# A change to a kernel

A Trainium2 kernel in Tile for eight cores. Each change is traced through the code before it is run; then its result is given, and at the end why.

## The reference

~~~python
import numpy as np
import jax
import jax.numpy as jnp
def _softmax(x, axis=-1):
    return jax.nn.softmax(x, axis=axis)
def _gelu(x):
    return jax.nn.gelu(x, approximate=True)
def _silu(x):
    return jax.nn.silu(x)
def _sigmoid(x):
    return jax.nn.sigmoid(x)
def _layernorm(x, axis=-1, eps=1e-5):
    m = jnp.mean(x, axis=axis, keepdims=True)
    v = jnp.var(x, axis=axis, keepdims=True)
    return (x - m) / jnp.sqrt(v + eps)
def _scatter_add(tgt, idx, src, axis=0):
    return tgt.at[idx].add(src)
def _segment_sum(src, seg, n):
    return jax.ops.segment_sum(src, seg, n)
kernel_name = 'mk_conv_preact_d1_conv_nchw128_9bf02f'
def setup_float32(seed: int = 0):
    np.random.seed(seed)
    _w = jnp.asarray
    def _rec_inputs():
        import jax
        import jax.numpy as jnp
        _gk = jax.random.key(0)
        x = -0.000296 + 1 * jax.random.normal(jax.random.fold_in(_gk, 1), (160, 128, 32, 32), jnp.float32)
        return x
    x = _rec_inputs()
    def _L0_conv_setup():
        import jax, jax.numpy as jnp
        import numpy as np
        N = 5
        IN_CH = 128
        OUT_CH = 128
        K = 3
        STRIDE = 1
        PAD = 1
        RES_DENOS = (3.0, 5.0)
        def _ste_floor(v):
            return v + jax.lax.stop_gradient(jnp.floor(v) - v)
        key = jax.random.key(0)
        kx, ku = jax.random.split(key)
        D = IN_CH * OUT_CH * K * K
        x = jax.random.normal(kx, (160, IN_CH, 32, 32), dtype=jnp.float32)
        U = jax.random.normal(ku, (N, D), dtype=jnp.float32) * jnp.sqrt(2.0 / D).astype(jnp.float32)
        return {'x': x, 'U': U}
    _L0_conv_all = _L0_conv_setup()
    _L0_conv_in = {k: v for k, v in _L0_conv_all.items() if k in ('U', )}
    del _L0_conv_all
    return {
        "x": x,
        "L0_conv_U": _L0_conv_in["U"],
    }
def reference_float32(x, L0_conv_U):
    import jax
    import jax.numpy as jnp
    def _L0_conv_ref(x, U):
        import jax, jax.numpy as jnp
        import numpy as np
        N = 5
        IN_CH = 128
        OUT_CH = 128
        K = 3
        STRIDE = 1
        PAD = 1
        RES_DENOS = (3.0, 5.0)
        def _ste_floor(v):
            return v + jax.lax.stop_gradient(jnp.floor(v) - v)
        beta = jnp.max(U)
        alpha = jnp.min(U)
        s1 = (beta - alpha) / RES_DENOS[0]
        v1 = s1 * _ste_floor(U / s1)
        s2 = s1 / RES_DENOS[1]
        v2 = s2 * _ste_floor((U - v1) / s2)
        w = (v1 + v2).reshape(OUT_CH * N, IN_CH, K, K)
        B, C, H, W = x.shape
        xb = x.reshape(B // N, N * C, H, W)
        act = jax.lax.conv_general_dilated(xb, w, window_strides=(STRIDE, STRIDE), padding=[(PAD, PAD), (PAD, PAD)], dimension_numbers=('NCHW', 'OIHW', 'NCHW'), feature_group_count=N)
        b2, c2, h2, w2 = act.shape
        return act.reshape(b2 * N, c2 // N, h2, w2)
    def _gn(v, G=32, eps=1e-5):
        B_, C_, H_, W_ = v.shape
        g = v.reshape(B_, G, C_ // G, H_, W_)
        m = jnp.mean(g, axis=(2, 3, 4), keepdims=True)
        s = jnp.var(g, axis=(2, 3, 4), keepdims=True)
        return ((g - m) / jnp.sqrt(s + eps)).reshape(v.shape)
    def _ln_c(v, eps=1e-6):
        m = jnp.mean(v, axis=1, keepdims=True)
        s = jnp.var(v, axis=1, keepdims=True)
        return (v - m) / jnp.sqrt(s + eps)
    def _ln_t(v, eps=1e-5):
        m = jnp.mean(v, axis=-1, keepdims=True)
        s = jnp.var(v, axis=-1, keepdims=True)
        return (v - m) / jnp.sqrt(s + eps)
    def _to_tokens(v):
        B_, C_, H_, W_ = v.shape
        return v.reshape(B_, C_, H_ * W_).transpose(0, 2, 1)
    def _from_tokens(t, like):
        B_, C_, H_, W_ = like.shape
        return t.transpose(0, 2, 1).reshape(B_, C_, H_, W_)
    x = x + _L0_conv_ref(_gn(x), L0_conv_U)
    return x
def setup_inputs():
    return {k: jnp.asarray(v).astype(jnp.bfloat16) for k, v in setup_float32(0).items()}
def reference(**inputs):
    out = reference_float32(**{k: v.astype(jnp.float32) for k, v in inputs.items()})
    return jax.tree.map(lambda v: v.astype(jnp.bfloat16), out)
~~~

## The kernel

This version passes the check below.

~~~python
import concourse.bass as bass
import concourse.tile as tile
from concourse import mybir
from concourse.libnrt import get_dma_mask_from_physical, logical_to_physical_core_id, PhysicalAddress
from concourse.masks import make_identity
BF = mybir.dt.bfloat16
F32 = mybir.dt.float32
ET = mybir.EngineType
ALU = mybir.AluOpType
ACTF = mybir.ActivationFunctionType
AX = mybir.AxisListType
N_ARMS = 256
COUNTS = (4, 4, 4, 4, 5)
PAIR = 2
SLOTS = 4
MAGIC = 1.5 * 2.0**23
def input_shard_spec():
    return {}
def positions():
    return [(s, p) for s in range(5) for p in range(COUNTS[s])]
def image_of(rank, s, p):
    shared = 7 * COUNTS[s]
    if rank == 0:
        q = shared + p
    else:
        q = 7 * p + rank - 1
    if q >= 32 or (rank == 0 and p >= 32 - shared):
        return None
    return 5 * q + s
def messages():
    n = len(positions())
    groups, j = [], 0
    while j < n:
        k = min(PAIR, n - j)
        groups.append(list(range(j, j + k)))
        j += k
    return groups
def kernel(tc, ins, outs):
    nc = tc.nc
    x_d = ins["x"].rearrange("b c h w -> c b (h w)")
    u_d = ins["L0_conv_U"].rearrange("n (o k) -> n o k", o=128)
    out_d = outs[0].rearrange("b c h w -> c b (h w)")
    pos = positions()
    msgs = messages()
    n_pos = len(pos)
    with (
        tc.sbuf_pool(name="keep", bufs=1) as keep,
        tc.sbuf_pool(name="work", bufs=3) as work,
        tc.psum_pool(name="ps_t", bufs=3) as ps_t,
        tc.psum_pool(name="ps_c", bufs=4) as ps_c,
        tc.psum_pool(name="ps_s", bufs=1) as ps_s,
    ):
        recv = {
            (r, k): keep.tile([128, PAIR, 1024], BF, name=f"recv_{r}_{k}")
            for r in range(1, 8)
            for k in range(SLOTS)
        }
        xt = [keep.tile([128, len(g), 1024], BF, name=f"x_{m}") for m, g in enumerate(msgs)]
        where = {j: (m, i) for m, g in enumerate(msgs) for i, j in enumerate(g)}
        ut = [keep.tile([128, 1152], BF, name=f"u_{s}") for s in range(5)]
        wt = [keep.tile([128, 9, 128], BF, name=f"w_{s}") for s in range(5)]
        xp = [keep.tile([128, 34, 34], BF, name=f"xp_{i}") for i in range(4)]
        with tc.collective(
            replica_groups=[list(range(8))],
            shared_outs=[t[:] for t in recv.values()],
            sems=8 * SLOTS,
        ) as cc:
            arrived = {(r, k): cc.sems[(r - 1) * SLOTS + k] for r, k in recv}
            ack = cc.sems[7 * SLOTS :]
            for s in range(5):
                (nc.sync if s % 2 == 0 else nc.scalar).dma_start(out=ut[s][:], in_=u_d[s])
            ident = keep.tile([128, 128], BF, name="ident")
            make_identity(nc, ident[:])
            ones2 = keep.tile([2, 128], BF, name="ones2")
            nc.vector.memset(ones2[:], 1.0)
            half = keep.tile([128, 1], F32, name="half")
            nc.vector.memset(half[:], -0.5 + 2.0**-20)
            eps = keep.tile([128, 1], F32, name="eps")
            nc.vector.memset(eps[:], 1e-5)
            gmask = keep.tile([128, 128], F32, name="gmask")
            nc.vector.memset(gmask[:], 0.25)
            g3 = gmask[:].rearrange("p (g k) -> p g k", k=4)
            nc.gpsimd.affine_select(
                out=g3, in_=g3, pattern=[[-4, 32], [0, 4]], compare_op=ALU.is_ge,
                fill=0.0, base=0, channel_multiplier=1,
            )
            nc.gpsimd.affine_select(
                out=g3, in_=g3, pattern=[[4, 32], [0, 4]], compare_op=ALU.is_ge,
                fill=0.0, base=3, channel_multiplier=-1,
            )
            for t in xp:
                nc.gpsimd.memset(t[:], 0.0)
            for m, g in enumerate(msgs):
                for i, j in enumerate(g):
                    if any(image_of(r, *pos[j]) is None for r in range(8)):
                        nc.gpsimd.memset(xt[m][:, i, :], 0.0)
            for arm in tc.SwitchCoreId([ET.SP], n=N_ARMS):
                r = arm.logical % 8
                for j, (s, p) in enumerate(pos):
                    b = image_of(r, s, p)
                    if b is not None:
                        m, i = where[j]
                        nc.sync.dma_start(out=xt[m][:, i, :], in_=x_d[:, b, :])
            mx = keep.tile([128, 1152], BF, name="mx")
            mn = keep.tile([128, 1152], BF, name="mn")
            for eng, dst, op in ((nc.vector, mx, ALU.max), (nc.vector, mn, ALU.min)):
                eng.tensor_tensor(out=dst[:], in0=ut[0][:], in1=ut[1][:], op=op)
                for s in range(2, 5):
                    eng.tensor_tensor(out=dst[:], in0=dst[:], in1=ut[s][:], op=op)
            mm = keep.tile([128, 2], BF, name="mm")
            nc.vector.tensor_reduce(out=mm[:, 0:1], in_=mx[:], axis=AX.X, op=ALU.max)
            nc.vector.tensor_reduce(out=mm[:, 1:2], in_=mn[:], axis=AX.X, op=ALU.min, negate=True)
            pt = ps_s.tile([2, 128], F32, name="pt")
            nc.tensor.matmul(pt[:], lhsT=mm[:], rhs=ident[:], start=True, stop=True)
            rm = keep.tile([2, 1], BF, name="rm")
            nc.vector.tensor_reduce(out=rm[:], in_=pt[:], axis=AX.X, op=ALU.max)
            pr = ps_s.tile([128, 1], F32, name="pt")
            nc.tensor.matmul(pr[:], lhsT=ones2[:], rhs=rm[:], start=True, stop=True)
            s2 = keep.tile([128, 1], F32, name="s2")
            nc.vector.tensor_scalar(out=s2[:], in0=pr[:], scalar1=1.0 / 15.0, scalar2=None, op0=ALU.mult)
            inv = keep.tile([128, 1], F32, name="inv")
            nc.vector.reciprocal(out=inv[:], in_=s2[:])
            def weights(s):
                u3 = ut[s][:].rearrange("p (i t) -> p i t", t=9)
                for b in range(3):
                    pw = ps_t.tile([128, 3, 128], F32, name="pw")
                    for t in range(3):
                        nc.tensor.matmul(pw[:, t, :], lhsT=u3[:, :, 3 * b + t], rhs=ident[:], start=True, stop=True)
                    tf = work.tile([128, 3, 128], F32, name="tf")
                    nc.scalar.activation(out=tf[:], in_=pw[:], func=ACTF.Identity, bias=half[:], scale=inv[:])
                    nc.vector.tensor_scalar(
                        out=wt[s][:, 3 * b : 3 * b + 3, :], in0=tf[:], scalar1=MAGIC, scalar2=-MAGIC,
                        op0=ALU.add, op1=ALU.add,
                    )
            def stats(js):
                n = len(js)
                mv = work.tile([128, n, 2], F32, name="mv")
                for i, j in enumerate(js):
                    st = work.tile([128, 2, 6], F32, name="st")
                    m, k = where[j]
                    for h in range(2):
                        nc.vector.bn_stats(out=st[:, h, :], in_=xt[m][:, k, 512 * h : 512 * h + 512])
                    nc.vector.bn_aggr(out=mv[:, i, :], in_=st[:])
                sq = work.tile([128, n], F32, name="sq")
                nc.vector.tensor_tensor(out=sq[:], in0=mv[:, :, 0], in1=mv[:, :, 0], op=ALU.mult)
                nc.vector.tensor_tensor(out=mv[:, :, 1], in0=mv[:, :, 1], in1=sq[:], op=ALU.add)
                pg = ps_s.tile([128, n, 2], F32, name="pt")
                nc.tensor.matmul(pg[:], lhsT=gmask[:], rhs=mv[:], start=True, stop=True)
                gm = work.tile([128, n, 2], F32, name="gm")
                nc.vector.tensor_copy(out=gm[:], in_=pg[:])
                var = work.tile([128, n], F32, name="var")
                nc.vector.tensor_tensor(out=var[:], in0=gm[:, :, 0], in1=gm[:, :, 0], op=ALU.mult)
                nc.vector.tensor_tensor(out=var[:], in0=gm[:, :, 1], in1=var[:], op=ALU.subtract)
                rstd = work.tile([128, n], F32, name="rstd")
                nc.scalar.activation(out=var[:], in_=var[:], func=ACTF.Sqrt, bias=eps[:])
                nc.vector.reciprocal(out=rstd[:], in_=var[:])
                nb = work.tile([128, n], F32, name="nb")
                nc.vector.scalar_tensor_tensor(
                    out=nb[:], in0=gm[:, :, 0], scalar=-1.0, in1=rstd[:], op0=ALU.mult, op1=ALU.mult
                )
                return [(rstd[:, i : i + 1], nb[:, i : i + 1]) for i in range(n)]
            def conv(j, rstd, nb):
                s, _ = pos[j]
                m, k = where[j]
                xi = xt[m][:, k, :]
                pad = xp[j % len(xp)]
                nc.scalar.activation(
                    out=pad[:, 1:33, 1:33], in_=xi.rearrange("p (h w) -> p h w", w=32),
                    func=ACTF.Identity, bias=nb, scale=rstd,
                )
                for h in range(2):
                    ps = ps_c.tile([128, 512], F32, name="ps")
                    for t in range(9):
                        dy, dx = divmod(t, 3)
                        nc.tensor.matmul(
                            ps[:].rearrange("p (h w) -> p h w", w=32), lhsT=wt[s][:, t, :],
                            rhs=pad[:, 16 * h + dy : 16 * h + dy + 16, dx : dx + 32],
                            start=t == 0, stop=t == 8,
                        )
                    half_x = xi[:, 512 * h : 512 * h + 512]
                    nc.vector.scalar_tensor_tensor(
                        out=half_x, in0=ps[:], scalar=s2[:], in1=half_x, op0=ALU.mult, op1=ALU.add
                    )
            done = 0
            batches = [[0], [1, 2, 3]]
            j = 4
            while j < n_pos:
                k = min(4, n_pos - j)
                batches.append(list(range(j, j + k)))
                j += k
            ready_sets = set()
            for js in batches:
                norm = stats(js)
                for j, (a, b) in zip(js, norm):
                    if pos[j][0] not in ready_sets:
                        ready_sets.add(pos[j][0])
                        weights(pos[j][0])
                    conv(j, a, b)
            def images(r, m):
                return [image_of(r, *pos[j]) for j in msgs[m]]
            for arm in tc.SwitchCoreId([ET.Pool, ET.SP], n=N_ARMS):
                me = arm.logical % 8
                chip = arm.logical - me
                phys = lambda rank: PhysicalAddress.from_phys(
                    logical_to_physical_core_id(chip + rank, arm.node_id_4), node_id=arm.node_id_4
                )
                if me:
                    to = phys(0)
                    mask = get_dma_mask_from_physical(arm.pa.phys, to.phys)
                    for m in range(len(msgs)):
                        n = sum(b is not None for b in images(me, m))
                        if not n:
                            continue
                        if m >= SLOTS:
                            cc.wait_inc(ack[m % SLOTS], 1, block_collective=True)
                        k = m % SLOTS
                        cc.remote_dma(
                            recv[me, k][:, :n, :], xt[m][:, :n, :], remote_sem=arrived[me, k],
                            pid=to.pnc, routing_id=to.rid, dma_engine_mask=mask,
                        )
                else:
                    cc.wait_entry_barrier(synchronizes=[recv[1, 0][:]])
                    for m in range(len(msgs)):
                        for i, b in enumerate(images(0, m)):
                            if b is not None:
                                nc.sync.dma_start(out=out_d[:, b, :], in_=xt[m][:, i, :])
                        for r in range(1, 8):
                            bs = [b for b in images(r, m) if b is not None]
                            if not bs:
                                continue
                            k = m % SLOTS
                            frm = phys(r)
                            mask = get_dma_mask_from_physical(frm.phys, arm.pa.phys)
                            cc.wait_inc(arrived[r, k], mask.bit_count(), acquire=[recv[r, k][:]])
                            for i, b in enumerate(bs):
                                nc.sync.dma_start(out=out_d[:, b, :], in_=recv[r, k][:, i, :])
                            later = m + SLOTS
                            if later < len(msgs) and any(b is not None for b in images(r, later)):
                                back = get_dma_mask_from_physical(arm.pa.phys, frm.phys)
                                cc.remote_sem_update(
                                    ack[k], pid=frm.pnc, routing_id=frm.rid,
                                    dma_engine_mask=back & -back, release=[recv[r, k][:]],
                                )
~~~

## The check

Each version is built for the chip and then run in the instruction-level simulator with its race detector on. The run must end, and the outputs must be finite and agree with the reference within bounds. A version can fail by a data race, a semaphore race, a deadlock, NaN or inf, wrong values, a read of memory that it has not written, or a refusal by the build. The simulator fills memory that was never written with NaN and refuses most reads of bytes that still belong to an earlier tile. Tile gives a tile its slot at its first write; tiles of one tag take their slots in the order in which the code first writes them, while other ready work may be reordered; a deadlock over slots is found when the kernel is built.

## Change 1, to the kernel above

~~~diff
--- before.py
+++ after.py
@@ -10,67 +10,83 @@
 ACTF = mybir.ActivationFunctionType
 AX = mybir.AxisListType
 N_ARMS = 256
-COUNTS = (4, 4, 4, 4, 5)
-PAIR = 2
+COUNTS = (4, 4, 4, 5, 5)
 SLOTS = 4
 MAGIC = 1.5 * 2.0**23
+N_WARM = 24
 def input_shard_spec():
     return {}
-def positions():
-    return [(s, p) for s in range(5) for p in range(COUNTS[s])]
-def image_of(rank, s, p):
+POS = [(s, p) for s in range(5) for p in range(COUNTS[s])]
+FIRST = [sum(COUNTS[:s]) for s in range(5)]
+N_POS = len(POS)
+MSGS = [[0], [0], [1]] + [[j, j + 1] for j in range(2, N_POS, 2)]
+def image_of(rank, j):
+    s, p = POS[j]
     shared = 7 * COUNTS[s]
-    if rank == 0:
-        q = shared + p
-    else:
-        q = 7 * p + rank - 1
-    if q >= 32 or (rank == 0 and p >= 32 - shared):
+    q = shared + p if rank == 0 else 7 * p + rank - 1
+    if q >= 32:
         return None
     return 5 * q + s
-def messages():
-    n = len(positions())
-    groups, j = [], 0
-    while j < n:
-        k = min(PAIR, n - j)
-        groups.append(list(range(j, j + k)))
-        j += k
-    return groups
 def kernel(tc, ins, outs):
     nc = tc.nc
     x_d = ins["x"].rearrange("b c h w -> c b (h w)")
     u_d = ins["L0_conv_U"].rearrange("n (o k) -> n o k", o=128)
     out_d = outs[0].rearrange("b c h w -> c b (h w)")
-    pos = positions()
-    msgs = messages()
-    n_pos = len(pos)
     with (
         tc.sbuf_pool(name="keep", bufs=1) as keep,
         tc.sbuf_pool(name="work", bufs=3) as work,
         tc.psum_pool(name="ps_t", bufs=3) as ps_t,
         tc.psum_pool(name="ps_c", bufs=4) as ps_c,
         tc.psum_pool(name="ps_s", bufs=1) as ps_s,
+        tc.manual_schedule(engines={ET.PE, ET.Activation, ET.DVE, ET.SP, ET.Pool}),
     ):
         recv = {
-            (r, k): keep.tile([128, PAIR, 1024], BF, name=f"recv_{r}_{k}")
+            (r, k): keep.tile([128, 2, 1024], BF, name=f"recv_{r}_{k}")
             for r in range(1, 8)
             for k in range(SLOTS)
         }
-        xt = [keep.tile([128, len(g), 1024], BF, name=f"x_{m}") for m, g in enumerate(msgs)]
-        where = {j: (m, i) for m, g in enumerate(msgs) for i, j in enumerate(g)}
+        xt = []
+        for m, g in enumerate(MSGS):
+            shape = [128, 512] if m < 2 else [128, len(g) * 1024]
+            xt.append(keep.tile(shape, BF, name=f"x_{m}"))
+        def half_of(j, h):
+            if j == 0:
+                return xt[h][:, :]
+            m = 2 if j == 1 else 3 + (j - 2) // 2
+            k = 0 if j == 1 else (j - 2) % 2
+            return xt[m][:, 1024 * k + 512 * h : 1024 * k + 512 * h + 512]
+        def whole(j):
+            m = 2 if j == 1 else 3 + (j - 2) // 2
+            k = 0 if j == 1 else (j - 2) % 2
+            return xt[m][:, 1024 * k : 1024 * k + 1024]
         ut = [keep.tile([128, 1152], BF, name=f"u_{s}") for s in range(5)]
         wt = [keep.tile([128, 9, 128], BF, name=f"w_{s}") for s in range(5)]
         xp = [keep.tile([128, 34, 34], BF, name=f"xp_{i}") for i in range(4)]
         with tc.collective(
             replica_groups=[list(range(8))],
             shared_outs=[t[:] for t in recv.values()],
-            sems=8 * SLOTS,
+            sems=7 * SLOTS + 2,
         ) as cc:
             arrived = {(r, k): cc.sems[(r - 1) * SLOTS + k] for r, k in recv}
             ack = cc.sems[7 * SLOTS :]
-            for s in range(5):
-                (nc.sync if s % 2 == 0 else nc.scalar).dma_start(out=ut[s][:], in_=u_d[s])
-            ident = keep.tile([128, 128], BF, name="ident")
-            make_identity(nc, ident[:])
+            def load(j):
+                for arm in tc.SwitchCoreId([ET.SP], n=N_ARMS):
+                    for i in j:
+                        b = image_of(arm.logical % 8, i)
+                        if b is None:
+                            continue
+                        if i == 0:
+                            for h in range(2):
+                                nc.sync.dma_start(out=half_of(0, h), in_=x_d[:, b, 512 * h : 512 * h + 512])
+                        else:
+                            nc.sync.dma_start(out=whole(i), in_=x_d[:, b, :])
+            nc.sync.dma_start(out=ut[0][:], in_=u_d[0])
+            nc.scalar.dma_start(out=ut[1][:], in_=u_d[1])
+            nc.scalar.dma_start(out=ut[2][:], in_=u_d[2])
+            nc.scalar.dma_start(out=ut[4][:], in_=u_d[4])
+            nc.sync.dma_start(out=ut[3][:], in_=u_d[3])
+            warm = keep.tile([128, 512], BF, name="warm")
+            nc.vector.memset(warm[:], 0.0)
             ones2 = keep.tile([2, 128], BF, name="ones2")
             nc.vector.memset(ones2[:], 1.0)
             half = keep.tile([128, 1], F32, name="half")
@@ -79,6 +95,8 @@
             nc.vector.memset(eps[:], 1e-5)
             gmask = keep.tile([128, 128], F32, name="gmask")
             nc.vector.memset(gmask[:], 0.25)
+            ident = keep.tile([128, 128], BF, name="ident")
+            make_identity(nc, ident[:])
             g3 = gmask[:].rearrange("p (g k) -> p g k", k=4)
             nc.gpsimd.affine_select(
                 out=g3, in_=g3, pattern=[[-4, 32], [0, 4]], compare_op=ALU.is_ge,
@@ -90,85 +108,157 @@
             )
             for t in xp:
                 nc.gpsimd.memset(t[:], 0.0)
-            for m, g in enumerate(msgs):
-                for i, j in enumerate(g):
-                    if any(image_of(r, *pos[j]) is None for r in range(8)):
-                        nc.gpsimd.memset(xt[m][:, i, :], 0.0)
-            for arm in tc.SwitchCoreId([ET.SP], n=N_ARMS):
-                r = arm.logical % 8
-                for j, (s, p) in enumerate(pos):
-                    b = image_of(r, s, p)
-                    if b is not None:
-                        m, i = where[j]
-                        nc.sync.dma_start(out=xt[m][:, i, :], in_=x_d[:, b, :])
+            for j in range(N_POS):
+                if any(image_of(r, j) is None for r in range(8)):
+                    nc.gpsimd.memset(whole(j), 0.0)
+            root = keep.tile([128, 1], F32, name="root")
+            nc.scalar.activation(out=root[:], in_=eps[:], func=ACTF.Sqrt)
+            load(range(N_POS))
+            u3 = [u[:].rearrange("p (i t) -> p i t", t=9) for u in ut]
+            stage = {}
+            def w_turn(s, c):
+                pw = ps_t.tile([128, 3, 128], F32, name="pw")
+                for t in range(3):
+                    nc.tensor.matmul(pw[:, t, :], lhsT=u3[s][:, :, 3 * c + t], rhs=ident[:], start=True, stop=True)
+                stage[s, c] = pw
+            def w_scale(s, c):
+                tf = work.tile([128, 3, 128], F32, name="tf")
+                pw = stage.pop((s, c))
+                nc.scalar.activation(out=tf[:], in_=pw[:], func=ACTF.Identity, bias=half[:], scale=inv[:])
+                stage[s, c] = tf
+            def w_round(s, c):
+                tf = stage.pop((s, c))
+                nc.vector.tensor_scalar(
+                    out=wt[s][:, 3 * c : 3 * c + 3, :], in0=tf[:], scalar1=MAGIC, scalar2=-MAGIC,
+                    op0=ALU.add, op1=ALU.add,
+                )
+            def bn(j, mv, i):
+                st = work.tile([128, 2, 6], F32, name="st")
+                for h in range(2):
+                    nc.vector.bn_stats(out=st[:, h, :], in_=half_of(j, h))
+                nc.vector.bn_aggr(out=mv[:, i, :], in_=st[:])
+            def second_moment(mv, n):
+                sq = work.tile([128, n], F32, name="sq")
+                nc.vector.tensor_tensor(out=sq[:], in0=mv[:, :, 0], in1=mv[:, :, 0], op=ALU.mult)
+                nc.vector.tensor_tensor(out=mv[:, :, 1], in0=mv[:, :, 1], in1=sq[:], op=ALU.add)
+            def spread(mvs, n):
+                pg = ps_s.tile([128, n, 2], F32, name="pt")
+                for i, mv in enumerate(mvs):
+                    nc.tensor.matmul(pg[:], lhsT=gmask[:], rhs=mv[:], start=i == 0, stop=i == len(mvs) - 1)
+                return pg
+            def norm_of(pg, n):
+                gm = work.tile([128, n, 2], F32, name="gm")
+                nc.vector.tensor_copy(out=gm[:], in_=pg[:])
+                var = work.tile([128, n], F32, name="var")
+                nc.vector.tensor_tensor(out=var[:], in0=gm[:, :, 0], in1=gm[:, :, 0], op=ALU.mult)
+                nc.vector.tensor_tensor(out=var[:], in0=gm[:, :, 1], in1=var[:], op=ALU.subtract)
+                nc.vector.tensor_scalar(out=var[:], in0=var[:], scalar1=0.0, scalar2=None, op0=ALU.max)
+                std = work.tile([128, n], F32, name="std")
+                nc.scalar.activation(out=std[:], in_=var[:], func=ACTF.Sqrt, bias=eps[:])
+                rstd = work.tile([128, n], F32, name="rstd")
+                nc.vector.reciprocal(out=rstd[:], in_=std[:])
+                nb = work.tile([128, n], F32, name="nb")
+                nc.vector.scalar_tensor_tensor(
+                    out=nb[:], in0=gm[:, :, 0], scalar=-1.0, in1=rstd[:], op0=ALU.mult, op1=ALU.mult
+                )
+                return [(rstd[:, i : i + 1], nb[:, i : i + 1]) for i in range(n)]
+            def normalise(j, ab):
+                pad = xp[j % len(xp)]
+                if j == 0:
+                    for h in range(2):
+                        nc.scalar.activation(
+                            out=pad[:, 1 + 16 * h : 17 + 16 * h, 1:33],
+                            in_=half_of(0, h).rearrange("p (h w) -> p h w", w=32),
+                            func=ACTF.Identity, bias=ab[1], scale=ab[0],
+                        )
+                else:
+                    nc.scalar.activation(
+                        out=pad[:, 1:33, 1:33], in_=whole(j).rearrange("p (h w) -> p h w", w=32),
+                        func=ACTF.Identity, bias=ab[1], scale=ab[0],
+                    )
+            for i in range(N_WARM):
+                pd = ps_c.tile([128, 512], F32, name="ps")
+                nc.tensor.matmul(pd[:], lhsT=warm[:, :128], rhs=warm[:], start=True, stop=True)
+            for c in range(3):
+                w_turn(0, c)
             mx = keep.tile([128, 1152], BF, name="mx")
             mn = keep.tile([128, 1152], BF, name="mn")
-            for eng, dst, op in ((nc.vector, mx, ALU.max), (nc.vector, mn, ALU.min)):
-                eng.tensor_tensor(out=dst[:], in0=ut[0][:], in1=ut[1][:], op=op)
-                for s in range(2, 5):
-                    eng.tensor_tensor(out=dst[:], in0=dst[:], in1=ut[s][:], op=op)
+            for s in range(1, 5):
+                for dst, op in ((mx, ALU.max), (mn, ALU.min)):
+                    a = ut[0] if s == 1 else dst
+                    nc.vector.tensor_tensor(out=dst[:], in0=a[:], in1=ut[s][:], op=op)
+            for n in (576, 288):
+                for dst, op in ((mx, ALU.max), (mn, ALU.min)):
+                    nc.vector.tensor_tensor(out=dst[:, :n], in0=dst[:, :n], in1=dst[:, n : 2 * n], op=op)
             mm = keep.tile([128, 2], BF, name="mm")
-            nc.vector.tensor_reduce(out=mm[:, 0:1], in_=mx[:], axis=AX.X, op=ALU.max)
-            nc.vector.tensor_reduce(out=mm[:, 1:2], in_=mn[:], axis=AX.X, op=ALU.min, negate=True)
-            pt = ps_s.tile([2, 128], F32, name="pt")
+            nc.vector.tensor_reduce(out=mm[:, 0:1], in_=mx[:, :288], axis=AX.X, op=ALU.max)
+            nc.vector.tensor_reduce(out=mm[:, 1:2], in_=mn[:, :288], axis=AX.X, op=ALU.min, negate=True)
+            junk = keep.tile([128, 512], BF, name="junk")
+            mv0 = []
+            for h in range(2):
+                mv = keep.tile([128, 1, 2], F32, name=f"mv0_{h}")
+                nc.scalar.activation(
+                    out=junk[:], in_=half_of(0, h), func=ACTF.Identity, scale=1.0 / 1024, accum_out=mv[:, 0, 0:1]
+                )
+                nc.scalar.activation(
+                    out=junk[:], in_=half_of(0, h), func=ACTF.Square, scale=1.0 / 32, accum_out=mv[:, 0, 1:2]
+                )
+                mv0.append(mv)
+            pg = spread(mv0, 1)
+            pt = ps_c.tile([2, 128], F32, name="ps")
             nc.tensor.matmul(pt[:], lhsT=mm[:], rhs=ident[:], start=True, stop=True)
+            norm = {0: norm_of(pg, 1)[0]}
+            normalise(0, norm[0])
             rm = keep.tile([2, 1], BF, name="rm")
             nc.vector.tensor_reduce(out=rm[:], in_=pt[:], axis=AX.X, op=ALU.max)
-            pr = ps_s.tile([128, 1], F32, name="pt")
+            pr = ps_c.tile([128, 1], F32, name="ps")
             nc.tensor.matmul(pr[:], lhsT=ones2[:], rhs=rm[:], start=True, stop=True)
             s2 = keep.tile([128, 1], F32, name="s2")
             nc.vector.tensor_scalar(out=s2[:], in0=pr[:], scalar1=1.0 / 15.0, scalar2=None, op0=ALU.mult)
             inv = keep.tile([128, 1], F32, name="inv")
             nc.vector.reciprocal(out=inv[:], in_=s2[:])
-            def weights(s):
-                u3 = ut[s][:].rearrange("p (i t) -> p i t", t=9)
-                for b in range(3):
-                    pw = ps_t.tile([128, 3, 128], F32, name="pw")
-                    for t in range(3):
-                        nc.tensor.matmul(pw[:, t, :], lhsT=u3[:, :, 3 * b + t], rhs=ident[:], start=True, stop=True)
-                    tf = work.tile([128, 3, 128], F32, name="tf")
-                    nc.scalar.activation(out=tf[:], in_=pw[:], func=ACTF.Identity, bias=half[:], scale=inv[:])
-                    nc.vector.tensor_scalar(
-                        out=wt[s][:, 3 * b : 3 * b + 3, :], in0=tf[:], scalar1=MAGIC, scalar2=-MAGIC,
-                        op0=ALU.add, op1=ALU.add,
-                    )
-            def stats(js):
-                n = len(js)
-                mv = work.tile([128, n, 2], F32, name="mv")
-                for i, j in enumerate(js):
-                    st = work.tile([128, 2, 6], F32, name="st")
-                    m, k = where[j]
-                    for h in range(2):
-                        nc.vector.bn_stats(out=st[:, h, :], in_=xt[m][:, k, 512 * h : 512 * h + 512])
-                    nc.vector.bn_aggr(out=mv[:, i, :], in_=st[:])
-                sq = work.tile([128, n], F32, name="sq")
-                nc.vector.tensor_tensor(out=sq[:], in0=mv[:, :, 0], in1=mv[:, :, 0], op=ALU.mult)
-                nc.vector.tensor_tensor(out=mv[:, :, 1], in0=mv[:, :, 1], in1=sq[:], op=ALU.add)
-                pg = ps_s.tile([128, n, 2], F32, name="pt")
-                nc.tensor.matmul(pg[:], lhsT=gmask[:], rhs=mv[:], start=True, stop=True)
-                gm = work.tile([128, n, 2], F32, name="gm")
-                nc.vector.tensor_copy(out=gm[:], in_=pg[:])
-                var = work.tile([128, n], F32, name="var")
-                nc.vector.tensor_tensor(out=var[:], in0=gm[:, :, 0], in1=gm[:, :, 0], op=ALU.mult)
-                nc.vector.tensor_tensor(out=var[:], in0=gm[:, :, 1], in1=var[:], op=ALU.subtract)
-                rstd = work.tile([128, n], F32, name="rstd")
-                nc.scalar.activation(out=var[:], in_=var[:], func=ACTF.Sqrt, bias=eps[:])
-                nc.vector.reciprocal(out=rstd[:], in_=var[:])
-                nb = work.tile([128, n], F32, name="nb")
-                nc.vector.scalar_tensor_tensor(
-                    out=nb[:], in0=gm[:, :, 0], scalar=-1.0, in1=rstd[:], op0=ALU.mult, op1=ALU.mult
-                )
-                return [(rstd[:, i : i + 1], nb[:, i : i + 1]) for i in range(n)]
-            def conv(j, rstd, nb):
-                s, _ = pos[j]
-                m, k = where[j]
-                xi = xt[m][:, k, :]
+            for c in range(3):
+                w_scale(0, c)
+                w_round(0, c)
+            steps = [[] for _ in range(2 * N_POS)]
+            box = {}
+            def later(k, f, *a):
+                steps[k].append(lambda: f(*a))
+            def bn_into(key, js, i):
+                if i == 0:
+                    box[key] = work.tile([128, len(js), 2], F32, name="mv")
+                bn(js[i], box[key], i)
+                if i == len(js) - 1:
+                    second_moment(box[key], len(js))
+            def finish(key, js):
+                pg = spread([box[key]], len(js))
+                for j, ab in zip(js, norm_of(pg, len(js))):
+                    norm[j] = ab
+            def norm_late(j):
+                normalise(j, norm[j])
+            later(0, bn_into, "one", [1], 0)
+            later(1, finish, "one", [1])
+            later(1, norm_late, 1)
+            for n in range((N_POS - 2) // 2):
+                a, b = 2 * n + 2, 2 * n + 3
+                k = 4 * n if n else 1
+                later(k, bn_into, n, [a, b], 0)
+                later(k + 1, bn_into, n, [a, b], 1)
+                later(k + 2, finish, n, [a, b])
+                later(k + 2, norm_late, a)
+                later(4 * n + 3 if n else 4, norm_late, b)
+            for s in range(1, 5):
+                for c in range(3):
+                    k = 2 * FIRST[s] - 6 + c
+                    later(k, w_turn, s, c)
+                    later(k, w_scale, s, c)
+                    later(k + 1, w_round, s, c)
+            for j in range(N_POS):
+                s, _ = POS[j]
                 pad = xp[j % len(xp)]
-                nc.scalar.activation(
-                    out=pad[:, 1:33, 1:33], in_=xi.rearrange("p (h w) -> p h w", w=32),
-                    func=ACTF.Identity, bias=nb, scale=rstd,
-                )
                 for h in range(2):
+                    for f in steps[2 * j + h]:
+                        f()
                     ps = ps_c.tile([128, 512], F32, name="ps")
                     for t in range(9):
                         dy, dx = divmod(t, 3)
@@ -177,27 +267,28 @@
                             rhs=pad[:, 16 * h + dy : 16 * h + dy + 16, dx : dx + 32],
                             start=t == 0, stop=t == 8,
                         )
-                    half_x = xi[:, 512 * h : 512 * h + 512]
+                    half_x = half_of(j, h)
                     nc.vector.scalar_tensor_tensor(
                         out=half_x, in0=ps[:], scalar=s2[:], in1=half_x, op0=ALU.mult, op1=ALU.add
                     )
-            done = 0
-            batches = [[0], [1, 2, 3]]
-            j = 4
-            while j < n_pos:
-                k = min(4, n_pos - j)
-                batches.append(list(range(j, j + k)))
-                j += k
-            ready_sets = set()
-            for js in batches:
-                norm = stats(js)
-                for j, (a, b) in zip(js, norm):
-                    if pos[j][0] not in ready_sets:
-                        ready_sets.add(pos[j][0])
-                        weights(pos[j][0])
-                    conv(j, a, b)
+            def store(src, bs, m):
+                if m < 2:
+                    nc.sync.dma_start(out=out_d[:, bs[0], 512 * m : 512 * m + 512], in_=src)
+                elif len(bs) == 2 and (bs[1] - bs[0]) > 0 and m > 2:
+                    step = bs[1] - bs[0]
+                    nc.sync.dma_start(
+                        out=out_d[:, bs[0] : bs[1] + 1 : step, :], in_=src.rearrange("p (k n) -> p k n", k=2)
+                    )
+                else:
+                    for i, b in enumerate(bs):
+                        nc.sync.dma_start(out=out_d[:, b, :], in_=src[:, 1024 * i : 1024 * i + 1024])
             def images(r, m):
-                return [image_of(r, *pos[j]) for j in msgs[m]]
+                return [b for b in (image_of(r, j) for j in MSGS[m]) if b is not None]
+            def span(r, m):
+                if m < 2:
+                    return slice(0, 512)
+                have = [i for i, j in enumerate(MSGS[m]) if image_of(r, j) is not None]
+                return slice(1024 * have[0], 1024 * have[-1] + 1024) if have else None
             for arm in tc.SwitchCoreId([ET.Pool, ET.SP], n=N_ARMS):
                 me = arm.logical % 8
                 chip = arm.logical - me
@@ -207,37 +298,37 @@
                 if me:
                     to = phys(0)
                     mask = get_dma_mask_from_physical(arm.pa.phys, to.phys)
-                    for m in range(len(msgs)):
-                        n = sum(b is not None for b in images(me, m))
-                        if not n:
+                    for m in range(len(MSGS)):
+                        at = span(me, m)
+                        if at is None:
                             continue
-                        if m >= SLOTS:
-                            cc.wait_inc(ack[m % SLOTS], 1, block_collective=True)
+                        if m >= SLOTS and m % 2 == 0:
+                            cc.wait_inc(ack[m // 2 % 2], 1, block_collective=True)
                         k = m % SLOTS
                         cc.remote_dma(
-                            recv[me, k][:, :n, :], xt[m][:, :n, :], remote_sem=arrived[me, k],
-                            pid=to.pnc, routing_id=to.rid, dma_engine_mask=mask,
+                            recv[me, k][:].rearrange("p k n -> p (k n)")[:, at], xt[m][:, at],
+                            remote_sem=arrived[me, k], pid=to.pnc, routing_id=to.rid, dma_engine_mask=mask,
                         )
                 else:
                     cc.wait_entry_barrier(synchronizes=[recv[1, 0][:]])
-                    for m in range(len(msgs)):
-                        for i, b in enumerate(images(0, m)):
-                            if b is not None:
-                                nc.sync.dma_start(out=out_d[:, b, :], in_=xt[m][:, i, :])
+                    for m in range(len(MSGS)):
+                        bs = images(0, m)
+                        if bs:
+                            for i, b in enumerate(bs):
+                                store(xt[m][:, :512] if m < 2 else xt[m][:, 1024 * i : 1024 * i + 1024], [b], m)
                         for r in range(1, 8):
-                            bs = [b for b in images(r, m) if b is not None]
+                            bs = images(r, m)
                             if not bs:
                                 continue
                             k = m % SLOTS
                             frm = phys(r)
                             mask = get_dma_mask_from_physical(frm.phys, arm.pa.phys)
                             cc.wait_inc(arrived[r, k], mask.bit_count(), acquire=[recv[r, k][:]])
-                            for i, b in enumerate(bs):
-                                nc.sync.dma_start(out=out_d[:, b, :], in_=recv[r, k][:, i, :])
-                            later = m + SLOTS
-                            if later < len(msgs) and any(b is not None for b in images(r, later)):
+                            store(recv[r, k][:].rearrange("p k n -> p (k n)")[:, span(r, m)], bs, m)
+                            if m % 2 == 1 and m + SLOTS - 1 < len(MSGS) and images(r, m + SLOTS - 1):
                                 back = get_dma_mask_from_physical(arm.pa.phys, frm.phys)
                                 cc.remote_sem_update(
-                                    ack[k], pid=frm.pnc, routing_id=frm.rid,
-                                    dma_engine_mask=back & -back, release=[recv[r, k][:]],
+                                    ack[m // 2 % 2], pid=frm.pnc, routing_id=frm.rid,
+                                    dma_engine_mask=back & -back,
+                                    release=[recv[r, k - 1][:], recv[r, k][:]],
                                 )
~~~

### Trace

1. The hunks, in order.
 - Constants: COUNTS becomes (4,4,4,5,5), so 22 positions; MSGS is [0],[0],[1], then ten pairs [2,3]..[20,21], 13 messages.
 - `manual_schedule` over all five engines: program order becomes issue order.
 - `xt`: x_0 and x_1 are [128,512], x_2 is [128,1024], the rest [128,2048]; `half_of` and `whole` index them.
 - Semaphores: 28 arrivals plus 2 acks.
 - Loads, a `warm` tile, memsets of partial positions, a Sqrt into `root`.
 - Weights split into `w_turn`, `w_scale`, `w_round`; statistics into `bn`, `spread`, `norm_of`, `normalise`.
 - 24 warm matmuls on tag "ps"; `pt` and `pr` move to ps_c.
 - `steps` interleaves work with the convolution halves.
 - Send and receive: span slices, paired acks, a merged store.

2. Image coverage. For s=0..2, COUNTS 4: shared=28, rank 0 has q=28+p, p=0..3, so 28..31; the others have q=7p+r-1, 0..27. All are present. For s=3,4, COUNTS 5: shared=35, so rank 0 has q>=35 and None for all ten positions; the others have q=7p+r-1, and at p=4 q=28+r-1, valid for r=1..4 only. So 32 images per set are covered once. The dropped rank-0 condition p>=32-shared is 4 for s<=2 (never met) and is subsumed by q>=32 otherwise. Coverage closes.

3. Position indices. FIRST=[0,4,8,12,17]. j=16 is (3,4), j=21 is (4,4). Pairs: [12,13],[14,15],[16,17],[18,19],[20,21]. For r=5..7, j=16 is None and j=17 is (4,0): span is 1024..2048. j=21 is None: span is 0..1024. For the receiver, `store(recv[...][:, span], bs, m)` with one image slices 0..1024 of the sliced view, matching the sent range. Rank 0 sends nothing and `images(0,m)` is empty for m=8 upward. For m=3..7 it is full, and i indexes xt at 1024*i. Correct.

4. Merged store. [16,17], r=1: bs=[5*28+3=143, 4], difference negative, so separate stores. [2,3], r=1: q=14,21, b=70,105, step 35, slice 70:106:35 gives two images. Pair [4,5]: 1 and 36. [18,19]: (4,1),(4,2) step 35. All pairs inside one set except [16,17]; [12,13] is (3,0),(3,1). Last upper bound: r=4, [14,15] is (3,2),(3,3), q=17,24, b=88,123, in range. The src rearrange "p (k n)" with k=2 over 2048 columns matches [128,2,1024]. Closes.

5. Acks. The sender waits for m>=4 and even: m=4→ack[0], 6→ack[1], 8→ack[0], 10→ack[1], 12→ack[0]. The receiver releases at odd m with m+3<13: m=1→ack[0], for later m=4; m=3→ack[1], for 6; m=5→ack[0], for 8; 7→ack[1], for 10; 9→ack[0], for 12. At m=1, k=1: slots 0,1 are released, used by messages 4,5. m=3 releases slots 2,3 for 6,7. Every r=1..7 has images in messages 4..12: message 12 has j=20 at (4,3), valid. Can ack[0] take two increments before a wait? The m=5 release follows arrival of 5, sent after the wait at m=4. Ordered. Arrivals: slot k reuse at m+4 comes after the ack, which follows `wait_inc`. Release covers recv[r,k-1] and recv[r,k], whose reading stores are on SP; that list makes the update wait on both. The m=5 message goes without its own wait, but slot 1 was released with slot 0. Closes.

6. recv readiness. A single-image span writes part of the slot, and the store reads only that part; m=0,1 write 512 columns and the store reads `span` 0..512. Do stale bytes get read? No.

7. ack numbering: sems=30, `cc.sems[28:]` has two entries, index m//2%2 in 0..1. Closes.

8. Loads. All xt loads sit in one SP switch after ut[0] and ut[3]. j=0 splits to x_0, x_1, image present on every rank. Memset of None positions: `image_of(r,j) is None` for any r, so j=12..21; `whole(j)` valid as j>=2. On rank 0 these stay zero: variance 0, sqrt(1e-5) finite. Memset on Pool is then overwritten by DMA under Tile's dependencies.

9. Slots in program order under manual scheduling. ps_t has 3 bufs: `w_turn(0,0..2)` takes three; `w_scale` later reads each. For s=1: 2*4-6=2, so steps 2,3,4 do turn and scale together. Fine. work "tf" has 3 bufs: s=0 does scale, round in turn; later scale at k, round at k+1, at most two live.

10. ps_c has 4 bufs: warm tiles are released by nobody's read, and the next write on PE follows. `pt` is written, then `pr`, then conv tiles; pt is read by `rm`. PSUM fits: 3+4+1=8 banks. `spread` for position 0 uses ps_s with two accumulating matmuls, start then stop. Fine.

11. mv with 3 bufs in `work`. Keys: "one" at step 0, finished at step 1. n=0: k=1, bn at 1 and 2, finish at 3. n=1: k=4, finish 6. At most two live. Norm outputs: rstd and nb, 3 bufs, shared tag with shapes [128,1] and [128,2]. Allocation order: position 0, "one", n=0, n=1... The fourth (n=1, step 6) reuses position 0's slot, last read by `normalise(0)`. n=2 (step 10) reuses "one"; n=3 (step 14) reuses n=0, whose norm_late(3) is at step 4. Closes.

12. Is each step list order consistent? Step 1: finish "one", norm_late 1, bn n=0. `later(0,...)` precedes. n=0: k=1, finish at step 3, norm_late(2) at 3, norm_late(3) at 4. Conv j=2 begins at step 4: ready. n=1: a=4, finish at 6, norm_late(4) at 6, norm_late(5) at 7; conv 4 begins at 8. But xp has four pads: normalise(4) writes pad 0, last read by conv 0 at steps 0,1: already issued. normalise(5) at 7 writes pad 1, conv 1 at 2,3. n=9: k=36, finish 38, norm 20 at 38, 21 at 39; convs at 40, 42. Closes.

13. Weights timing: s=1, conv j=4 at step 8; rounds at 3,4,5. s=4: FIRST 17, k=28..30, round to 31, used at step 34. Within step 3 the order is n=0 work, then c=0 round, then c=1 turn, as `later` for c=0 (k+1=3) precedes c=1's turn. No key collision.

14. Is there a hazard in bn reading x after residual overwrites? bn of j precedes conv j; normalise too. For j=0, `half_of` is read by ACT for the sums before the residual writes.

15. Statistics of position 0. Per half, accum_out gives sum x/1024 and sum (x/32)^2 = sum x²/1024; two halves added by `spread` give mean and E[x²], gmask 0.25 averages the four channels. No memset is needed if accum_out overwrites. The existing `activation` accum writes [128,1] F32; the Trainium skill's ScalarE page gives an accumulator output summing fp32 results along the free dim. Does `junk` collide? Same ACT queue, Tile orders it.

16. Manual-schedule deadlock. PE order: warm, turns of ut[0], spread (needs ACT sums), pt (needs DVE), then pr (needs rm). DVE order: mx/mn, reduces, then norm_of copy (needs spread), var, reciprocal (needs ACT Sqrt), nb, then rm (needs pt), s2, inv. ACT: root, sums, Sqrt, normalise(0), then w_scale (needs inv). No cycle. Pool: make_identity, affine_select, memsets. SP: loads, stores. The gmask memset is on DVE; `affine_select` on `g3` waits on it.

17. In-place max fold: out `dst[:, :576]` equals in0, in1 is 576..1151, disjoint; then 288 with 288..575. Same quadrant starts. Max of [0..288] covers all 1152. Closes.

18. The dropped `eps`-input Sqrt reads `eps`, memset on DVE before. `warm` is memset first. `inv` is referenced by closure before definition but called later. `norm` and `mv` are defined before calls. Space: keep has recv 28×4 KiB=112 KiB; xt 1+1+2+40=44; ut 11.25; wt 11.25; xp 9.03; mx,mn 4.5; warm, junk 2; gmask .5, ident and ones2 .5: about 196 KiB. Work: tf 3×1.5=4.5 KiB and small tiles. In all near 201 KiB, against about 208 usable; the small tiles are padded, perhaps 128 B or less each: 11 keep small ones and ten work tags ×3, at worst 5 KiB.

19. The sum in bytes. recv 114688; xt 45056; ut 11520; wt 11520; xp 4×2312=9248; mx,mn 4608; warm,junk 2048; gmask, ident, ones2 1024: 199712. tf 4608 gives 204320. Small tiles taken at 128 B each as an upper bound: about nine in keep, 1152, and eight tags ×3 in work (st, mv, sq, gm, var, std, rstd, nb), 3072, total about 208544 against about 208 KiB. It fits; the old kernel held 22-image-free x of 42 KiB, so growth is small.

20. Weighing. The riskiest new access is the slot pair released by one ack, closed by `release=[recv[r, k - 1][:], recv[r, k][:]]` and the wait at every even m. The next is program-order waiting across PE, ACT and DVE, where the orders in step 16 form no cycle. No fault is established; the forecast is a pass, with residual doubt about unordered semaphore reuse and builder rules.

Verdict before the run: it passes the check (chance of passing: 72 in 100).

### Result

The version passed the check.

## Why change 1 passed

A near version gave wrong values:

~~~text
AssertionError: relative error 1.372809e-01 > 2e-2
assert 0.1372808578079449 < 0.02
~~~

From that version to this one:

~~~diff
--- before.py
+++ after.py
@@ -285,6 +285,9 @@
             def images(r, m):
                 return [b for b in (image_of(r, j) for j in MSGS[m]) if b is not None]
-            def size(r, m):
-                return 512 if m < 2 else 1024 * len(images(r, m))
+            def span(r, m):
+                if m < 2:
+                    return slice(0, 512)
+                have = [i for i, j in enumerate(MSGS[m]) if image_of(r, j) is not None]
+                return slice(1024 * have[0], 1024 * have[-1] + 1024) if have else None
             for arm in tc.SwitchCoreId([ET.Pool, ET.SP], n=N_ARMS):
                 me = arm.logical % 8
@@ -297,6 +300,6 @@
                     mask = get_dma_mask_from_physical(arm.pa.phys, to.phys)
                     for m in range(len(MSGS)):
-                        n = size(me, m)
-                        if not n:
+                        at = span(me, m)
+                        if at is None:
                             continue
                         if m >= SLOTS and m % 2 == 0:
@@ -304,5 +307,5 @@
                         k = m % SLOTS
                         cc.remote_dma(
-                            recv[me, k][:].rearrange("p k n -> p (k n)")[:, :n], xt[m][:, :n],
+                            recv[me, k][:].rearrange("p k n -> p (k n)")[:, at], xt[m][:, at],
                             remote_sem=arrived[me, k], pid=to.pnc, routing_id=to.rid, dma_engine_mask=mask,
                         )
@@ -322,5 +325,5 @@
                             mask = get_dma_mask_from_physical(frm.phys, arm.pa.phys)
                             cc.wait_inc(arrived[r, k], mask.bit_count(), acquire=[recv[r, k][:]])
-                            store(recv[r, k][:].rearrange("p k n -> p (k n)")[:, : size(r, m)], bs, m)
+                            store(recv[r, k][:].rearrange("p k n -> p (k n)")[:, span(r, m)], bs, m)
                             if m % 2 == 1 and m + SLOTS - 1 < len(MSGS) and images(r, m + SLOTS - 1):
                                 back = get_dma_mask_from_physical(arm.pa.phys, frm.phys)
~~~

The weak point is a message whose first position is absent. In message 8+2=10, `[16, 17]`, ranks 5 to 7 have no image at j=16 (q=32 to 34) but do have j=17, images 24, 29 and 34. In `xt` that image lies at columns 1024 to 2047. Columns 0 to 1023 hold the zeros of `nc.gpsimd.memset(whole(j), 0.0)`, still zero after the convolution and the residual.

`span` returns `slice(1024 * have[0], 1024 * have[-1] + 1024)`, so sender and receiver both use 1024 to 2047. The near version's `size` only counted images: 1024 columns, always from column 0. It sent and stored the zero block as three real images. Nothing was unordered or unwritten, so only the comparison could notice.

The message fits by arithmetic: three zero images of 160 give about sqrt(3/160) = 0.137, against the printed 0.1373. Message 12, `[20, 21]`, lacks its second image on those ranks, so a prefix was right there.

The deciding rule comes from the code: a count of images gives a prefix, and the prefix is right only when the absent position is last.

The trace in hindsight. The forecast was right. Step 3 decided it: span 1024..2048 for r=5..7, the same on both sides; step 20 ranked the ack pair above it. False steps:
- Step 4: "Last upper bound: r=4, [14,15]"; the largest is `[20, 21]` at r=4, images 124 and 159, slice end 160, still in range.
- Step 15: "The existing `activation` accum"; the kernel before has no `accum_out`.
- Step 18: "The dropped `eps`-input Sqrt" is added; "about 196 KiB" is 195.03; "near 201 KiB" is 199.5 before small tiles; "11 keep small ones" are nine; "ten work tags" are nine with tf.

The pass settles step 20's doubts on semaphore reuse and builder rules for the check, not for a chip.

To carry over. When a change packs several positions into one message and some ranks lack one, check which columns hold the present image, on the sender and the receiver, for a message whose first position is the missing one.
